# A change to a kernel

A Trainium2 kernel in Tile for eight cores. Each change is traced through the code before it is run; then its result is given, and at the end why.

## The inputs

From the reference program:

~~~python
kernel_name = 'mk_seq_preln_d1_jaxref_r8_8da034'
_drawn_inputs = setup_float32
def setup_float32(seed: int=0):
    np.random.seed(seed)
    _w = jnp.asarray
    def _L0_attn_setup():
        import jax, jax.numpy as jnp
        import numpy as np
        import math
        NUM_HEADS = 8
        EMB = 128
        HEAD_DIM = 128
        B, T = (1, 512)
        def sinusoidal_pe(T, d, dtype=jnp.float32):
            pos = jnp.arange(T, dtype=dtype)[:, None]
            inv_freq = jnp.exp(-math.log(10000.0) * jnp.arange(0, d, 2, dtype=dtype) / d)
            ang = pos * inv_freq[None, :]
            pe = jnp.zeros((T, d), dtype=dtype)
            pe = pe.at[:, 0::2].set(jnp.sin(ang))
            pe = pe.at[:, 1::2].set(jnp.cos(ang))
            return pe
        key = jax.random.key(0)
        ks = jax.random.split(key, 6)
        s = lambda fan_in: 1.0 / math.sqrt(fan_in)
        x = jax.random.normal(ks[0], (B, T, EMB), dtype=jnp.float32)
        Wq = jax.random.normal(ks[1], (EMB, NUM_HEADS * HEAD_DIM), dtype=jnp.float32) * s(EMB)
        bq = jax.random.normal(ks[2], (NUM_HEADS * HEAD_DIM,), dtype=jnp.float32) * s(EMB)
        Wkv = jax.random.normal(ks[3], (EMB, 2 * HEAD_DIM), dtype=jnp.float32) * s(EMB)
        bkv = jax.random.normal(ks[4], (2 * HEAD_DIM,), dtype=jnp.float32) * s(EMB)
        Wo = jax.random.normal(ks[5], (NUM_HEADS * HEAD_DIM, EMB), dtype=jnp.float32) * s(NUM_HEADS * HEAD_DIM)
        return {'x': x, 'Wq': Wq, 'bq': bq, 'Wkv': Wkv, 'bkv': bkv, 'Wo': Wo}
    _L0_attn_in = _L0_attn_setup()
    def _L0_ffn_setup():
        import jax, jax.numpy as jnp
        import numpy as np
        NUM_EXPERTS_TOTAL = 9
        TOP_K = 2
        key = jax.random.key(0)
        k0, k1, k2, k3, k4 = jax.random.split(key, 5)
        B, S, H, I = (2, 256, 128, 352)
        E = NUM_EXPERTS_TOTAL
        x = jax.random.normal(k0, (B, S, H), dtype=jnp.float32)
        Wr = jax.random.normal(k1, (H, E), dtype=jnp.float32) * 0.02
        Wg = jax.random.normal(k2, (E, H, I), dtype=jnp.float32) * 0.02
        Wu = jax.random.normal(k3, (E, H, I), dtype=jnp.float32) * 0.02
        Wd = jax.random.normal(k4, (E, I, H), dtype=jnp.float32) * 0.02
        return {'x': x, 'Wr': Wr, 'Wg': Wg, 'Wu': Wu, 'Wd': Wd}
    _L0_ffn_in = _L0_ffn_setup()
    _d = {'L0_attn_x': _L0_attn_in['x'], 'L0_attn_Wq': _L0_attn_in['Wq'], 'L0_attn_bq': _L0_attn_in['bq'], 'L0_attn_Wkv': _L0_attn_in['Wkv'], 'L0_attn_bkv': _L0_attn_in['bkv'], 'L0_attn_Wo': _L0_attn_in['Wo'], 'L0_ffn_Wr': _L0_ffn_in['Wr'], 'L0_ffn_Wg': _L0_ffn_in['Wg'], 'L0_ffn_Wu': _L0_ffn_in['Wu'], 'L0_ffn_Wd': _L0_ffn_in['Wd']}
    _x0 = _d['L0_attn_x']
    _d['L0_attn_x'] = jax.random.normal(jax.random.fold_in(jax.random.key(0), 1), (8, 512, 128), dtype=_x0.dtype)
    del _x0
    return _d
def setup_float32(seed=0):
    import zlib
    import numpy as np
    out = dict(_drawn_inputs(seed))
    spreads = {}
    factors = {'L0_attn_bq': 2.984,
     'L0_ffn_Wr': 8.0,
     'L0_ffn_Wg': 8.0,
     'L0_ffn_Wu': 8.0,
     'L0_ffn_Wd': 8.0}
    for name, (base, spread) in spreads.items():
        noise = np.random.default_rng([zlib.crc32(name.encode()), seed]).standard_normal(out[name].shape)
        drawn = base * np.exp(spread * noise) if base else spread * noise
        out[name] = jnp.asarray(drawn.astype(out[name].dtype))
    for name, factor in factors.items():
        out[name] = (out[name] * factor).astype(out[name].dtype)
    return out
def setup_inputs():
    return {k: jnp.asarray(v).astype(jnp.bfloat16) for k, v in setup_float32(0).items()}
~~~

## The kernel

This version passes the check below.

~~~python
import math
from contextlib import ExitStack
import numpy as np
import concourse.bass as bass
from concourse import mybir
F32 = mybir.dt.float32
BF = mybir.dt.bfloat16
FH = mybir.dt.float16
ACT = mybir.ActivationFunctionType
ALU = mybir.AluOpType
AX = mybir.AxisListType
T, E, H, NE, I = 512, 128, 8, 9, 352
NT = T // 128
SCALE = 1.0 / math.sqrt(128)
SHIFT = 6.0
ORDER = [0, 1, 2, 3]
LAG = 4
NWARM = 14
def input_shard_spec():
    return {"L0_attn_x": (("core_a", "core_b", "hbm"), None, None)}
def _pe_table():
    pos = np.arange(T, dtype=np.float64)[:, None]
    f = np.exp(-math.log(10000.0) * np.arange(0, E, 2, dtype=np.float64) / E)
    pe = np.zeros((T, E), np.float64)
    pe[:, 0::2] = np.sin(pos * f)
    pe[:, 1::2] = np.cos(pos * f)
    return np.ascontiguousarray(pe.T).astype(np.float16)
class Flow:
    def __init__(self):
        self.t = 0.0
        self.n = 0
        self.due = []
    def at(self, delay, fn, cost=0.0):
        self.n += 1
        self.due.append((self.t + delay, self.n, fn, cost))
        self.due.sort(key=lambda d: d[:2])
    def step(self):
        when, _, fn, cost = self.due.pop(0)
        fn()
        self.t += cost
    def main(self, cost, fn):
        while self.due and self.due[0][0] <= self.t:
            self.step()
        fn()
        self.t += cost
def kernel(tc, ins, outs):
    nc = tc.nc
    x, out = ins["L0_attn_x"], outs[0]
    Wq, bq, Wkv, bkv, Wo = (ins["L0_attn_" + n] for n in ("Wq", "bq", "Wkv", "bkv", "Wo"))
    Wr, Wg, Wu, Wd = (ins["L0_ffn_" + n] for n in ("Wr", "Wg", "Wu", "Wd"))
    ident_d = nc.inline_tensor(np.eye(128, dtype=np.float16), "ident")
    pe_d = nc.inline_tensor(_pe_table(), "pet")
    sel = np.zeros((128, NE, 128), np.float16)
    for e in range(NE):
        sel[e, e, :] = 1
    sel_d = nc.inline_tensor(sel, "sel")
    with ExitStack() as st:
        cp = st.enter_context(tc.sbuf_pool(name="const", bufs=1))
        sp = st.enter_context(tc.sbuf_pool(name="small", bufs=4))
        wp = st.enter_context(tc.sbuf_pool(name="work", bufs=4))
        nc.scalar.preload_act_table_set("exp_and_others")
        xt = cp.tile([128, NT, E], BF, name="xt")
        xr = x[0].rearrange("(t p) e -> p t e", p=128)
        nc.sync.dma_start(out=xt[:, 0:2], in_=xr[:, 0:2])
        nc.scalar.dma_start(out=xt[:, 2:4], in_=xr[:, 2:4])
        ident = cp.tile([128, 128], FH, name="identt")
        nc.sync.dma_start(out=ident[:], in_=ident_d[:, :])
        wkv = cp.tile([128, 256], BF, name="wkv")
        nc.scalar.dma_start(out=wkv[:], in_=Wkv[:, :])
        wq = cp.tile([128, 1024], BF, name="wq")
        nc.sync.dma_start(out=wq[:], in_=Wq[:, :])
        brow = cp.tile([10, 128], BF, name="brow")
        nc.scalar.dma_start(out=brow[0:8, :], in_=bq.rearrange("(h d) -> h d", d=128))
        nc.sync.dma_start(out=brow[8:10, :], in_=bkv.rearrange("(h d) -> h d", d=128))
        pet = cp.tile([128, T], FH, name="pett")
        nc.scalar.dma_start(out=pet[:], in_=pe_d[:, :])
        wo = cp.tile([128, H, E], BF, name="wo")
        nc.sync.dma_start(out=wo[:], in_=Wo.rearrange("(h d) e -> d h e", d=128))
        wr = cp.tile([128, NE], BF, name="wr")
        nc.sync.dma_start(out=wr[:], in_=Wr[:, :])
        wrh = cp.tile([128, NE], BF, name="wrh")
        selt = cp.tile([128, NE, 128], FH, name="selt")
        nc.sync.dma_start(out=selt[:], in_=sel_d[:, :, :])
        wg = cp.tile([128, NE, 384], BF, name="wg")
        wu = cp.tile([128, NE, 384], BF, name="wu")
        wd = cp.tile([128, NE, 3, E], BF, name="wd")
        for e0 in range(0, NE, 3):
            nc.sync.dma_start(out=wg[:, e0:e0 + 3, 0:I], in_=Wg[e0:e0 + 3].rearrange("e h i -> h e i"))
            nc.sync.dma_start(out=wu[:, e0:e0 + 3, 0:I], in_=Wu[e0:e0 + 3].rearrange("e h i -> h e i"))
        nc.sync.dma_start(out=wd[:, :, 0, :], in_=Wd[:, 0:128, :].rearrange("e i h -> i e h"))
        nc.sync.dma_start(out=wd[:, :, 1, :], in_=Wd[:, 128:256, :].rearrange("e i h -> i e h"))
        nc.sync.dma_start(out=wd[0:96, :, 2, :], in_=Wd[:, 256:352, :].rearrange("e i h -> i e h"))
        warm = cp.tile([128, 512], BF, name="warm")
        nc.vector.memset(warm[:], 0.0)
        mhalf = cp.tile([128, 4], F32, name="mhalf")
        nc.gpsimd.memset(mhalf[:], -0.5)
        vwo = cp.tile([128, NT, H, 129], FH, name="vwo")
        nc.gpsimd.memset(vwo[:, :, :, 128:129], 1.0)
        nc.gpsimd.memset(wg[:, :, I:384], 0.0)
        nc.gpsimd.memset(wu[:, :, I:384], 0.0)
        nc.gpsimd.memset(wd[96:128, :, 2, :], 0.0)
        cwT = cp.tile([128, T], FH, name="cwT")
        nc.gpsimd.memset(cwT[:], 0.0)
        def rstd(var, n):
            ve = sp.tile([128, n], F32, name="bve%d" % n)
            nc.vector.tensor_scalar(ve[:], var, 1e-5, None, op0=ALU.add)
            rs = sp.tile([128, n], F32, name="brs%d" % n)
            nc.gpsimd.tensor_tensor(rs[:], ve[:], mhalf[:, 0:n], op=ALU.pow)
            return rs
        xn = cp.tile([128, NT, E], FH, name="xn")
        xnT = cp.tile([128, T], FH, name="xnT")
        kT = cp.tile([128, T], FH, name="kT")
        vT = cp.tile([128, T], FH, name="vT")
        qT = cp.tile([128, H, T], FH, name="qT")
        bT = cp.tile([128, 10], F32, name="bT")
        identb = cp.tile([128, 128], BF, name="identb")
        x1p = cp.tile([128, NT, E], F32, name="x1p")
        x2 = cp.tile([128, NT, E], FH, name="x2")
        x2T = cp.tile([128, T], FH, name="x2T")
        lrec = cp.tile([128, NT, H], F32, name="lrec")
        cw = cp.tile([128, NT, NE], FH, name="cw")
        of = cp.tile([128, NT, E], BF, name="of")
        every = cp.tile([128, NT, 8, E], BF, name="every")
        pp = st.enter_context(tc.psum_pool(name="ps", bufs=1))
        TAGS = {"mm": 3, "po0": 1, "po1": 1, "po2": 1, "ch": 2}
        def bank(tag, name, dt=F32):
            return pp.tile([128, 512 if dt == F32 else 1024], dt, name=name, tag=tag, bufs=TAGS[tag])
        fl = Flow()
        eng = mybir.EngineType
        ms = tc.manual_schedule(engines={eng.PE, eng.Activation, eng.DVE})
        st.enter_context(ms)
        pwm = bank("mm", "pwm")
        for _ in range(NWARM):
            nc.tensor.matmul(pwm[:], warm[:, 0:128], warm[:], start=True, stop=True)
        mvs = []
        for t in range(NT):
            stt = sp.tile([128, 6], F32, name="bst")
            nc.vector.bn_stats(stt[:], xt[:, t, :])
            if t % 2 == 0:
                mv = sp.tile([128, 2, 2], F32, name="bmv")
                mvs.append(mv)
            nc.vector.bn_aggr(mv[:, t % 2, :], stt[:])
        for g in range(2):
            rs = rstd(mvs[g][:, :, 1], 2)
            for t in (2 * g, 2 * g + 1):
                nc.vector.tensor_scalar(xn[:, t, :], xt[:, t, :], mvs[g][:, t % 2, 0:1], rs[:, t % 2:t % 2 + 1],
                                        op0=ALU.subtract, op1=ALU.mult)
            pt = bank("ch", "pt", FH)
            for t in (2 * g, 2 * g + 1):
                nc.tensor.transpose(pt[:, (t % 2) * 128:(t % 2) * 128 + 128], xn[:, t, :], ident[:])
            (nc.vector.tensor_copy if g else nc.scalar.copy)(xnT[:, g * 256:(g + 1) * 256], pt[:, 0:256])
        nc.vector.tensor_copy(identb[:], ident[:])
        pb = bank("po2", "pb", BF)
        nc.tensor.transpose(pb[:, 0:10], brow[:], identb[0:10, 0:10])
        nc.vector.tensor_copy(bT[:], pb[:, 0:10])
        def kproj(tag):
            pk = bank(tag, "pk")
            nc.tensor.matmul(pk[:], wkv[:, 0:128], xnT[:], start=True, stop=True)
            nc.vector.scalar_tensor_tensor(kT[:], pk[:], bT[:, 8:9], pet[:], op0=ALU.add, op1=ALU.add)
        def vproj(tag):
            pv = bank(tag, "pv")
            nc.tensor.matmul(pv[:], wkv[:, 128:256], xnT[:], start=True, stop=True)
            nc.scalar.activation(vT[:], pv[:], ACT.Identity, bias=bT[:, 9:10])
        def qproj(h, tag):
            pq = bank(tag, "pq")
            if h % 2 == 1:
                nc.tensor.matmul(pq[:], wq[:, h * 128:(h + 1) * 128], xnT[:], start=True, stop=True)
                nc.vector.scalar_tensor_tensor(qT[:, h, :], pq[:], bT[:, h:h + 1], pet[:], op0=ALU.add, op1=ALU.add)
            else:
                nc.tensor.matmul(pq[:], ident[:], pet[:], start=True, stop=False)
                nc.tensor.matmul(pq[:], wq[:, h * 128:(h + 1) * 128], xnT[:], start=False, stop=True)
                nc.scalar.activation(qT[:, h, :], pq[:], ACT.Identity, bias=bT[:, h:h + 1])
        def vwoproj(t, hh, tag, on_act):
            pw = bank(tag, "pw")
            nc.tensor.matmul(pw[:], vT[:, t * 128:(t + 1) * 128],
                             wo[:, hh * 4:hh * 4 + 4, :].rearrange("p h e -> p (h e)"), start=True, stop=True)
            (nc.scalar.copy if on_act else nc.vector.tensor_copy)(
                vwo[:, t, hh * 4:hh * 4 + 4, 0:128], pw[:].rearrange("p (h e) -> p h e", e=128))
        pTs, pos = {}, {}
        def score(i, hh, kt):
            ps = bank("mm", "ps")
            pT = wp.tile([128, 4, 128], FH, name="pT", bufs=9)
            pTs[i, hh, kt] = pT
            nc.tensor.matmul(ps[:], kT[:, kt * 128:(kt + 1) * 128],
                             qT[:, hh * 4:hh * 4 + 4, i * 128:(i + 1) * 128], start=True, stop=True)
            nc.scalar.activation(pT[:].rearrange("p h q -> p (h q)"), ps[:], ACT.Exp, bias=-SHIFT, scale=SCALE)
            if kt == i:
                nc.gpsimd.affine_select(pT[:], pT[:], pattern=[[0, 4], [1, 128]], compare_op=ALU.is_ge,
                                        fill=0.0, base=0, channel_multiplier=-1)
        def pv(i, hh, kt, first, last):
            if i not in pos:
                pos[i] = [bank("po%d" % b, "po%d" % b) for b in range(3)]
            po, pT = pos[i], pTs.pop((i, hh, kt))
            for h in range(hh * 4, hh * 4 + 4):
                c = (h % 3) * 129
                nc.tensor.matmul(po[h // 3][:, c:c + 129], pT[:, h - hh * 4, :], vwo[:, kt, h, :],
                                 start=(first and h % 3 == 0), stop=last, skip_group_check=True)
        oscs = {}
        def norm(i, b, n, on_act=False):
            if i not in oscs:
                oscs[i] = wp.tile([128, H, E], FH, name="osc", bufs=2)
            v = pos[i][b][:, 0:387].rearrange("p (h c) -> p h c", c=129)[:, 0:n, :]
            nc.vector.reciprocal(lrec[:, i, b * 3:b * 3 + n], v[:, :, 128])
            if on_act:
                for h in range(n):
                    nc.scalar.activation(oscs[i][:, b * 3 + h, :], v[:, h, 0:128], ACT.Copy,
                                         scale=lrec[:, i, b * 3 + h:b * 3 + h + 1])
            else:
                nc.vector.tensor_tensor(oscs[i][:, b * 3:b * 3 + n, :], v[:, :, 0:128],
                                        lrec[:, i, b * 3:b * 3 + n].unsqueeze(2).to_broadcast([128, n, 128]), op=ALU.mult)
        chained, active = set(), set()
        def chain(i):
            q = slice(i * 128, (i + 1) * 128)
            S = {}
            def headsum():
                if len(active) == 2:
                    return fl.at(0.3, headsum, 0.6)
                active.add(i)
                ch = bank("ch", "ch")
                px = S["px"] = ch[:, 0:128]
                S["pt"] = ch[:, 128:192].bitcast(FH)
                S["pl"] = ch[:, 192:192 + NE]
                S["pc"] = ch[0:NE, 256:320].bitcast(FH)
                nc.tensor.matmul(px, identb[:], xt[:, i, :], start=True, stop=False)
                for h in range(H):
                    nc.tensor.matmul(px, ident[:], oscs[i][:, h, :], start=False, stop=(h == H - 1))
                fl.at(0.7, stats)
                fl.at(0.8, lambda: nc.scalar.copy(x1p[:, i, :], px))
            def stats():
                stt = sp.tile([128, 6], F32, name="bst")
                nc.vector.bn_stats(stt[:], S["px"])
                mv = S["mv"] = sp.tile([128, 2], F32, name="bmv2")
                nc.vector.bn_aggr(mv[:], stt[:])
                S["rs"] = rstd(mv[:, 1:2], 1)
                fl.at(1.4, normx)
            def normx():
                nc.vector.tensor_scalar(x2[:, i, :], S["px"], S["mv"][:, 0:1], S["rs"][:],
                                        op0=ALU.subtract, op1=ALU.mult)
                fl.at(0.7, tr, 0.07)
            def tr():
                nc.tensor.transpose(S["pt"], x2[:, i, :], ident[:])
                fl.at(0.2, trc)
            def trc():
                nc.vector.tensor_copy(x2T[:, q], S["pt"])
                fl.at(0.5, logits, 0.02)
            def logits():
                nc.tensor.matmul(S["pl"], x2T[:, q], wrh[:], start=True, stop=True)
                fl.at(0.2, top2)
            def top2():
                pl = S["pl"]
                mx = S["mx"] = sp.tile([128, 8], F32, name="mx")
                nc.vector.max(mx[:], pl)
                th = S["th"] = sp.tile([128, 1], F32, name="th")
                nc.scalar.activation(th[:], mx[:, 1:2], ACT.Tanh, scale=-1.0, bias=mx[:, 0:1])
                m2 = S["m2"] = sp.tile([128, NE], F32, name="m2")
                nc.vector.tensor_scalar(m2[:], pl, mx[:, 1:2], 0.5, op0=ALU.is_ge, op1=ALU.mult)
                m1 = S["m1"] = sp.tile([128, NE], F32, name="m1")
                nc.vector.scalar_tensor_tensor(m1[:], pl, mx[:, 0:1], m2[:], op0=ALU.is_ge, op1=ALU.subtract)
                fl.at(0.6, weights)
            def weights():
                nc.vector.scalar_tensor_tensor(cw[:, i, :], S["m1"][:], S["th"][:], S["m2"][:], op0=ALU.mult, op1=ALU.add)
                fl.at(0.5, cwt, 0.07)
            def cwt():
                nc.tensor.transpose(S["pc"], cw[:, i, :], ident[:])
                fl.at(0.2, cwc)
            def cwc():
                nc.vector.tensor_copy(cwT[0:NE, q], S["pc"])
                chained.add(i)
                active.remove(i)
            fl.at(2.0, headsum, 0.6)
        units = []
        for i in ORDER:
            for hh in range(2):
                s = [(i, hh, kt) for kt in range(i, -1, -1)]
                units.append((s, s if i == 0 else [s[1], s[0]] + s[2:]))
        S = [u for s, _ in units for u in s]
        S.insert(3, S.pop(1))
        P = []
        for _, p in units:
            for n, u in enumerate(p):
                P.append((u, n == 0, n == len(p) - 1))
        def emit_pv():
            (i, hh, kt), first, last = P.pop(0)
            fl.main(0.53, lambda: pv(i, hh, kt, first, last))
            if last:
                if hh == 0:
                    fl.at(0.15, lambda: norm(i, 0, 3))
                else:
                    fl.at(0.15, lambda: (norm(i, 1, 3), norm(i, 2, 2, i in (1, 2))))
                    chain(i)
        def emit_s():
            if S:
                u = S.pop(0)
                fl.main(0.263, lambda: score(*u))
        xss, hds, pouts = {}, {}, {}
        gb = [0]
        def bcast(i, e0):
            if e0 == 0:
                xss[i] = wp.tile([128, NE, 128], FH, name="xs", bufs=2)
            pbc = bank("mm", "pbc")
            for e in range(e0, e0 + 3):
                nc.tensor.matmul(pbc[:, (e - e0) * 128:(e - e0 + 1) * 128], selt[:, e, :], cwT[:, i * 128:(i + 1) * 128],
                                 start=(e == e0), stop=True, skip_group_check=True)
            fl.at(0.35, lambda: nc.vector.tensor_tensor(
                xss[i][:, e0:e0 + 3, :], pbc[:, 0:384].rearrange("p (e t) -> p e t", t=128),
                x2T[:, i * 128:(i + 1) * 128].unsqueeze(1).to_broadcast([128, 3, 128]), op=ALU.mult))
        kproj("mm")
        qproj(0, "po0")
        qproj(1, "mm")
        qproj(2, "po1")
        qproj(3, "po2")
        vproj("ch")
        emit_s()
        vwoproj(0, 0, "ch", False)
        qproj(4, "po0")
        emit_s()
        qproj(5, "po1")
        qproj(6, "po2")
        emit_s()
        vwoproj(0, 1, "ch", True)
        qproj(7, "ch")
        emit_s()
        rest = [(t, hh) for t in range(1, NT) for hh in range(2)]
        while P:
            if rest:
                t, hh = rest.pop(0)
                vwoproj(t, hh, "ch", hh)
                if t == 2 and hh == 1:
                    nc.vector.tensor_scalar(wrh[:], wr[:], 0.5, None, op0=ALU.mult)
            emit_s()
            emit_pv()
            if P and P[0][0] in ((3, 1, 2), (3, 1, 1), (3, 1, 0)):
                while ORDER[0] not in chained:
                    fl.step()
                e0 = (2 - P[0][0][2]) * 3
                fl.main(0.2, lambda: bcast(ORDER[0], e0))
        nc.scalar.preload_act_table_set("silu_and_others")
        def gateup(i, e):
            pg = bank("po%d" % (gb[0] % 2) if gb[0] else "mm", "pg")
            gb[0] += 1
            pu = bank("mm", "pu")
            for c in range(3):
                nc.tensor.matmul(pg[:, c * 128:(c + 1) * 128], wg[:, e, c * 128:(c + 1) * 128], x2T[:, i * 128:(i + 1) * 128],
                                 start=(c == 0), stop=True, skip_group_check=True)
            for c in range(3):
                nc.tensor.matmul(pu[:, c * 128:(c + 1) * 128], wu[:, e, c * 128:(c + 1) * 128], xss[i][:, e, :],
                                 start=(c == 0), stop=True, skip_group_check=True)
            sg = wp.tile([128, 384], BF, name="sg", bufs=6)
            nc.scalar.activation(sg[:], pg[:, 0:384], ACT.Silu)
            hd = hds[i, e] = wp.tile([128, 384], BF, name="hd", bufs=7)
            if e % 4 == 1:
                uc = wp.tile([128, 384], BF, name="uc")
                nc.scalar.copy(uc[:], pu[:, 0:384])
                nc.gpsimd.tensor_tensor(hd[:], sg[:], uc[:], op=ALU.mult)
            else:
                fl.at(0.9, lambda: nc.vector.tensor_mul(hd[:], sg[:], pu[:, 0:384]))
        def down(i, e):
            k = ORDER.index(i)
            if e == 0:
                while k % 2 and len(active) == 2:
                    fl.step()
                pouts[i] = bank("ch" if k % 2 else "po2", "pout")
            hd = hds.pop((i, e))
            po = pouts[i][:, 0:128]
            for c in range(3):
                nc.tensor.matmul(po, hd[:, c * 128:(c + 1) * 128], wd[:, e, c, :],
                                 start=(e == 0 and c == 0), stop=(e == NE - 1 and c == 2), skip_group_check=True)
            if e == NE - 1:
                fl.at(0.3, lambda: done(i, k, po))
        def done(i, k, po):
            nc.vector.tensor_add(of[:, i, :], po, x1p[:, i, :])
            cc.remote_dma_broadcast_einops(every[:, i], of[:, i, :], remote_sem=cc.sems[k], repeat="R p f -> S p R f")
        with tc.collective(replica_groups=[list(range(8))], shared_outs=[every[:]], sems=NT) as cc:
            steps = [(i, e) for i in ORDER for e in range(NE)]
            for n in range(len(steps) + LAG):
                if n < len(steps):
                    i, e = steps[n]
                    k = ORDER.index(i)
                    fl.main(0.4, lambda: gateup(i, e))
                    if k + 1 < NT and e >= 5 and e < 8:
                        while ORDER[k + 1] not in chained:
                            fl.step()
                        fl.main(0.2, lambda: bcast(ORDER[k + 1], (e - 5) * 3))
                if n >= LAG:
                    fl.main(0.2, lambda: down(*steps[n - LAG]))
            while fl.due:
                fl.step()
            for k, i in enumerate(ORDER):
                cc.wait_inc(cc.sems[k], 16, acquire=[every[:, i]])
                nc.sync.dma_start(out=out[:, i * 128:(i + 1) * 128, :].rearrange("r p e -> p r e"), in_=every[:, i])
~~~

## The check

Each version is built for the chip and then run in the instruction-level simulator with its race detector on. The run must end, and the outputs must be finite and agree with the reference within bounds. A version can fail by a data race, a semaphore race, a deadlock, NaN or inf, wrong values, a read of memory that it has not written, or a refusal by the build. The simulator fills memory that was never written with NaN and refuses most reads of bytes that still belong to an earlier tile. Tile gives a tile its slot at its first write; tiles of one tag take their slots in the order in which the code first writes them, while other ready work may be reordered; a deadlock over slots is found when the kernel is built. The race detector takes semaphore waits and drains, with what follows from them, as order. Queue order serves between TensorE's matmuls and transposes, except in the row-tile case below; on another engine it does not order a compute instruction's write after an earlier compute instruction's read, whatever the distance. It also counts as data races, when nothing orders them, two engines on one PSUM bank and 32-partition quadrant, reads included; two matmuls from different row tiles of one tiling mode into one bank and quadrant; and two Pool instructions in which different Q7 cores both read or both write the same 16 partitions, the cores being counted from each operand's start partition. A wait on an engine's compute instruction covers its earlier compute instructions. Most reads of SBUF or PSUM bytes last written under another tensor's name are refused, padding included.

## Change 1, to the kernel above

~~~diff
--- before.py
+++ after.py
@@ -15,7 +15,7 @@
 SHIFT = 6.0
 ORDER = [0, 1, 2, 3]
 LAG = 4
-NWARM = 14
+NWARM = 10
 def input_shard_spec():
     return {"L0_attn_x": (("core_a", "core_b", "hbm"), None, None)}
 def _pe_table():
@@ -95,12 +95,12 @@
         mhalf = cp.tile([128, 4], F32, name="mhalf")
         nc.gpsimd.memset(mhalf[:], -0.5)
         vwo = cp.tile([128, NT, H, 129], FH, name="vwo")
-        nc.gpsimd.memset(vwo[:, :, :, 128:129], 1.0)
-        nc.gpsimd.memset(wg[:, :, I:384], 0.0)
-        nc.gpsimd.memset(wu[:, :, I:384], 0.0)
-        nc.gpsimd.memset(wd[96:128, :, 2, :], 0.0)
+        nc.vector.memset(vwo[:, :, :, 128:129], 1.0)
+        nc.vector.memset(wg[:, :, I:384], 0.0)
+        nc.vector.memset(wu[:, :, I:384], 0.0)
+        nc.vector.memset(wd[96:128, :, 2, :], 0.0)
         cwT = cp.tile([128, T], FH, name="cwT")
-        nc.gpsimd.memset(cwT[:], 0.0)
+        nc.vector.memset(cwT[:], 0.0)
         def rstd(var, n):
             ve = sp.tile([128, n], F32, name="bve%d" % n)
             nc.vector.tensor_scalar(ve[:], var, 1e-5, None, op0=ALU.add)
@@ -132,26 +132,32 @@
         pwm = bank("mm", "pwm")
         for _ in range(NWARM):
             nc.tensor.matmul(pwm[:], warm[:, 0:128], warm[:], start=True, stop=True)
-        mvs = []
-        for t in range(NT):
-            stt = sp.tile([128, 6], F32, name="bst")
-            nc.vector.bn_stats(stt[:], xt[:, t, :])
-            if t % 2 == 0:
-                mv = sp.tile([128, 2, 2], F32, name="bmv")
-                mvs.append(mv)
-            nc.vector.bn_aggr(mv[:, t % 2, :], stt[:])
-        for g in range(2):
-            rs = rstd(mvs[g][:, :, 1], 2)
-            for t in (2 * g, 2 * g + 1):
-                nc.vector.tensor_scalar(xn[:, t, :], xt[:, t, :], mvs[g][:, t % 2, 0:1], rs[:, t % 2:t % 2 + 1],
+        def ln1_stats(g):
+            mv = sp.tile([128, 2, 2], F32, name="bmv")
+            sts = [sp.tile([128, 6], F32, name="bst") for _ in range(2)]
+            for j in range(2):
+                nc.vector.bn_stats(sts[j][:], xt[:, 2 * g + j, :])
+            for j in range(2):
+                nc.vector.bn_aggr(mv[:, j, :], sts[j][:])
+            return mv, rstd(mv[:, :, 1], 2)
+        def ln1_norm(g, mv, rs):
+            for j in range(2):
+                nc.vector.tensor_scalar(xn[:, 2 * g + j, :], xt[:, 2 * g + j, :], mv[:, j, 0:1], rs[:, j:j + 1],
                                         op0=ALU.subtract, op1=ALU.mult)
             pt = bank("ch", "pt", FH)
-            for t in (2 * g, 2 * g + 1):
-                nc.tensor.transpose(pt[:, (t % 2) * 128:(t % 2) * 128 + 128], xn[:, t, :], ident[:])
-            (nc.vector.tensor_copy if g else nc.scalar.copy)(xnT[:, g * 256:(g + 1) * 256], pt[:, 0:256])
-        nc.vector.tensor_copy(identb[:], ident[:])
-        pb = bank("po2", "pb", BF)
-        nc.tensor.transpose(pb[:, 0:10], brow[:], identb[0:10, 0:10])
+            for j in range(2):
+                nc.tensor.transpose(pt[:, j * 128:(j + 1) * 128], xn[:, 2 * g + j, :], ident[:])
+            if g == 0:
+                nc.scalar.copy(xnT[:, 0:256], pt[:, 0:256])
+                nc.vector.tensor_copy(identb[:], ident[:])
+                pb = bank("po2", "pb", BF)
+                nc.tensor.transpose(pb[:, 0:10], brow[:], identb[0:10, 0:10])
+                return pb
+            nc.vector.tensor_copy(xnT[:, 256:512], pt[:, 0:256])
+        st0 = ln1_stats(0)
+        st1 = ln1_stats(1)
+        pb = ln1_norm(0, *st0)
+        ln1_norm(1, *st1)
         nc.vector.tensor_copy(bT[:], pb[:, 0:10])
         def kproj(tag):
             pk = bank(tag, "pk")
@@ -160,10 +166,10 @@
         def vproj(tag):
             pv = bank(tag, "pv")
             nc.tensor.matmul(pv[:], wkv[:, 128:256], xnT[:], start=True, stop=True)
-            nc.scalar.activation(vT[:], pv[:], ACT.Identity, bias=bT[:, 9:10])
+            nc.vector.tensor_scalar(vT[:], pv[:], bT[:, 9:10], None, op0=ALU.add)
         def qproj(h, tag):
             pq = bank(tag, "pq")
-            if h % 2 == 1:
+            if h in (1, 4, 6):
                 nc.tensor.matmul(pq[:], wq[:, h * 128:(h + 1) * 128], xnT[:], start=True, stop=True)
                 nc.vector.scalar_tensor_tensor(qT[:, h, :], pq[:], bT[:, h:h + 1], pet[:], op0=ALU.add, op1=ALU.add)
             else:
@@ -196,18 +202,21 @@
                 nc.tensor.matmul(po[h // 3][:, c:c + 129], pT[:, h - hh * 4, :], vwo[:, kt, h, :],
                                  start=(first and h % 3 == 0), stop=last, skip_group_check=True)
         oscs = {}
-        def norm(i, b, n, on_act=False):
+        def norm(i, parts, on_act=()):
             if i not in oscs:
                 oscs[i] = wp.tile([128, H, E], FH, name="osc", bufs=2)
-            v = pos[i][b][:, 0:387].rearrange("p (h c) -> p h c", c=129)[:, 0:n, :]
-            nc.vector.reciprocal(lrec[:, i, b * 3:b * 3 + n], v[:, :, 128])
-            if on_act:
-                for h in range(n):
-                    nc.scalar.activation(oscs[i][:, b * 3 + h, :], v[:, h, 0:128], ACT.Copy,
-                                         scale=lrec[:, i, b * 3 + h:b * 3 + h + 1])
-            else:
-                nc.vector.tensor_tensor(oscs[i][:, b * 3:b * 3 + n, :], v[:, :, 0:128],
-                                        lrec[:, i, b * 3:b * 3 + n].unsqueeze(2).to_broadcast([128, n, 128]), op=ALU.mult)
+            v = [pos[i][b][:, 0:387].rearrange("p (h c) -> p h c", c=129)[:, 0:min(3, H - 3 * b), :] for b in range(3)]
+            for b in parts:
+                nc.vector.reciprocal(lrec[:, i, b * 3:b * 3 + v[b].shape[1]], v[b][:, :, 128])
+            for b in parts:
+                n = v[b].shape[1]
+                if b in on_act:
+                    for h in range(n):
+                        nc.scalar.activation(oscs[i][:, b * 3 + h, :], v[b][:, h, 0:128], ACT.Copy,
+                                             scale=lrec[:, i, b * 3 + h:b * 3 + h + 1])
+                else:
+                    nc.vector.tensor_tensor(oscs[i][:, b * 3:b * 3 + n, :], v[b][:, :, 0:128],
+                                            lrec[:, i, b * 3:b * 3 + n].unsqueeze(2).to_broadcast([128, n, 128]), op=ALU.mult)
         chained, active = set(), set()
         def chain(i):
             q = slice(i * 128, (i + 1) * 128)
@@ -229,10 +238,15 @@
             def stats():
                 stt = sp.tile([128, 6], F32, name="bst")
                 nc.vector.bn_stats(stt[:], S["px"])
+                S["stt"] = stt
+                fl.at(0.25, aggr)
+            def aggr():
                 mv = S["mv"] = sp.tile([128, 2], F32, name="bmv2")
-                nc.vector.bn_aggr(mv[:], stt[:])
-                S["rs"] = rstd(mv[:, 1:2], 1)
-                fl.at(1.4, normx)
+                nc.vector.bn_aggr(mv[:], S["stt"][:])
+                fl.at(0.2, eps)
+            def eps():
+                S["rs"] = rstd(S["mv"][:, 1:2], 1)
+                fl.at(1.0, normx)
             def normx():
                 nc.vector.tensor_scalar(x2[:, i, :], S["px"], S["mv"][:, 0:1], S["rs"][:],
                                         op0=ALU.subtract, op1=ALU.mult)
@@ -251,12 +265,18 @@
                 mx = S["mx"] = sp.tile([128, 8], F32, name="mx")
                 nc.vector.max(mx[:], pl)
                 th = S["th"] = sp.tile([128, 1], F32, name="th")
-                nc.scalar.activation(th[:], mx[:, 1:2], ACT.Tanh, scale=-1.0, bias=mx[:, 0:1])
+                fl.at(0.2, ranks)
+            def ranks():
+                pl, mx = S["pl"], S["mx"]
+                nc.scalar.activation(S["th"][:], mx[:, 1:2], ACT.Tanh, scale=-1.0, bias=mx[:, 0:1])
                 m2 = S["m2"] = sp.tile([128, NE], F32, name="m2")
                 nc.vector.tensor_scalar(m2[:], pl, mx[:, 1:2], 0.5, op0=ALU.is_ge, op1=ALU.mult)
+                fl.at(0.25, ranks2)
+            def ranks2():
+                pl, mx, m2 = S["pl"], S["mx"], S["m2"]
                 m1 = S["m1"] = sp.tile([128, NE], F32, name="m1")
                 nc.vector.scalar_tensor_tensor(m1[:], pl, mx[:, 0:1], m2[:], op0=ALU.is_ge, op1=ALU.subtract)
-                fl.at(0.6, weights)
+                fl.at(0.25, weights)
             def weights():
                 nc.vector.scalar_tensor_tensor(cw[:, i, :], S["m1"][:], S["th"][:], S["m2"][:], op0=ALU.mult, op1=ALU.add)
                 fl.at(0.5, cwt, 0.07)
@@ -284,9 +304,9 @@
             fl.main(0.53, lambda: pv(i, hh, kt, first, last))
             if last:
                 if hh == 0:
-                    fl.at(0.15, lambda: norm(i, 0, 3))
+                    fl.at(0.15, lambda: norm(i, (0,)))
                 else:
-                    fl.at(0.15, lambda: (norm(i, 1, 3), norm(i, 2, 2, i in (1, 2))))
+                    fl.at(0.15, lambda: norm(i, (1, 2), (2,) if i in (1, 2) else ()))
                     chain(i)
         def emit_s():
             if S:
@@ -313,20 +333,22 @@
         emit_s()
         vwoproj(0, 0, "ch", False)
         qproj(4, "po0")
+        qproj(5, "po1")
         emit_s()
-        qproj(5, "po1")
         qproj(6, "po2")
-        emit_s()
-        vwoproj(0, 1, "ch", True)
         qproj(7, "ch")
         emit_s()
-        rest = [(t, hh) for t in range(1, NT) for hh in range(2)]
+        vwoproj(0, 1, "ch", False)
+        emit_s()
+        vw = {0: (1, 0, False), 1: (1, 1, True), 3: (2, 0, True), 4: (2, 1, False), 8: (3, 0, True), 10: (3, 1, False)}
+        npv = 0
         while P:
-            if rest:
-                t, hh = rest.pop(0)
-                vwoproj(t, hh, "ch", hh)
-                if t == 2 and hh == 1:
-                    nc.vector.tensor_scalar(wrh[:], wr[:], 0.5, None, op0=ALU.mult)
+            if npv in vw:
+                t, hh, on_act = vw[npv]
+                vwoproj(t, hh, "ch", on_act)
+            if npv == 7:
+                nc.vector.tensor_scalar(wrh[:], wr[:], 0.5, None, op0=ALU.mult)
+            npv += 1
             emit_s()
             emit_pv()
             if P and P[0][0] in ((3, 1, 2), (3, 1, 1), (3, 1, 0)):
~~~

### Trace

1. Hunks, in the diff's order.
 - `NWARM` goes from 14 to 10: fewer matmuls into `pwm`, tag `mm`.
 - Five memsets (`vwo`, `wg`, `wu`, `wd[96:128]`, `cwT`) go from Pool to Vector.
 - The first layer norm becomes `ln1_stats` and `ln1_norm`. Tags `bst`, `bmv`, `bve2`, `brs2`, `ch` (`pt`) and `po2` (`pb`, now made at g=0).
 - `vproj` evacuates on Vector, and `qproj` uses Vector for heads 1, 4 and 6.
 - `norm` takes a list of banks; reciprocals come first, then the scalings.
 - `chain` splits `stats` into `stats`, `aggr`, `eps`, and `top2` into `top2`, `ranks`, `ranks2`.
 - The prologue order changes. The six later `vwoproj` calls, tag `ch`, move from iterations 0 to 5 to iterations 0, 1, 3, 4, 8 and 10. `wrh` is written at iteration 7.

2. Warm matmuls: each has `start=True, stop=True` on a result nobody reads, so the count carries no data.

3. Memsets: Vector may write SBUF, and `wd[96:128]` starts on a quadrant. Each region still gets its bytes from a memset or a DMA: columns `I:384` against `0:I`, rows 96 to 127 against 0 to 95. All five precede every reader in the code, and each has one output and no input, so the two-input hang rule does not apply.

4. Layer norm: does any slot get tight? `bst` is written four times with 4 bufs, `bmv` twice, `pt` twice with `ch` at 2. `pb` is written after `identb` is copied, and `bT` is copied from `pb` after the g=1 work. `pb` holds `po2` until that copy, and the next `po2` tile is `qproj(3,"po2")`, later in the code. `xnT` gets columns 0:256 and 256:512 before `kproj`. This closes.

5. `vproj` on Vector: one PSUM tensor input and one `[128,1]` fp32 pointer `bT[:, 9:10]` in SBUF, output fp16 in SBUF. The Trainium skill's PSUM page allows one tensor input from PSUM, so the operands are legal. `qproj` 4 and 6 use the form that heads 1, 3, 5 and 7 already had, and `ident` plus `pet` is accumulated for the others. Values are equal.

6. Prologue order. `S` after `S.insert(3, S.pop(1))` begins (0,0,0), (1,0,1), (1,0,0), (0,1,0). The first three need heads 0 to 3, written by `qproj` 0 to 3. The fourth needs heads 4 to 7 and is emitted after `qproj(7,"ch")`. Closed.

7. Is `vwo[t]` written before `pv` reads it? `P` by iteration: 3 is (1,0,1), 5 is (1,1,1), 7 is (2,0,2), 10 is (2,1,2), 13 is (3,0,3), 17 is (3,1,3). The producers run at iterations 0, 1, 3, 4, 8 and 10, each ahead of its first reader; iteration 10 even needs (2,1) from iteration 4. No read precedes its write.

8. `norm`: `min(3, H - 3 * b)` gives 3, 3, 2, matching the old widths. `lrec` is written before each scaling. Same values.

9. Split chain: `S["stt"]`, `S["mv"]`, `S["rs"]`, `S["th"]`, `S["m2"]` are each set in an earlier closure of the same chain. `th` is first written in `ranks`. Dependences hold.

10. Tag `ch` has two slots. A chain's `ch` tile lives from `headsum` to `cwc`, and `headsum` limits chains to two with `if len(active) == 2`. `vwoproj` has no such guard. Can a moved `vwoproj` arrive while both slots are held? The flow clock can be run by hand. Four `emit_s` calls give t = 1.052; each iteration adds 0.263 and 0.53.
 - Iteration 0 ends at 1.845. Iteration 1 ends at 2.638 with (0,1,0) last, so `chain(0)` puts `headsum` at 4.638.
 - Iterations 2, 3 and 4 end at 3.431, 4.224 and 5.017. At iteration 4 the checks are made at 4.224 and 4.487, before 4.638.
 - Iteration 5: at 5.017 `headsum` 0 runs, `active` = {0}, t = 5.617; `stats` is due 5.717. The score takes t to 5.88, `stats` and the `x1p` copy run (`aggr` due 6.13), pv ends at 6.41. (1,1,1) is last, so `headsum` 1 is due at 8.41.

11. Continuing.
 - Iteration 6: at 6.41 `aggr` runs, `eps` due 6.61. At 6.673 `eps` runs, `normx` due 7.673. End 7.203.
 - Iteration 7: `wrh` is written, before any `logits`. End 7.996.
 - Iteration 8: `vwoproj(3,0,"ch",True)`. Only chain 0 holds a slot; the other was freed by the copy of (2,1). The tile fits. At 7.996 `normx` runs, `tr` due 8.696. At 8.259 nothing is due. End 8.789.
 - Iteration 9: at 8.789 `headsum` 1 (8.41) runs. `len(active)` is 1, so it takes the second slot, and `active` = {0, 1}, t = 9.389. `tr` 0 runs, t = 9.459, `trc` due 9.589. Score ends at 9.722. Then `stats` 1 runs (`aggr` due 9.972), and `trc` 0 runs (`logits` due 10.222). pv ends at 10.252.

12. Iteration 10: `if npv in vw` fires before any `fl.main`, so nothing more of either chain has been emitted. `vwoproj(3, 1, "ch", False)` writes `pw` with `nc.tensor.matmul(pw[:], ...)`. Both `ch` slots belong to chains 0 and 1. Chain 0 still needs `logits`, `top2`, `cwt`, `cwc` on its tile; chain 1 needs everything from `aggr` on, with `normx` reading `S["px"]`.

13. Could those later instructions run first and free a slot? `tc.manual_schedule(engines={eng.PE, eng.Activation, eng.DVE})` sets PE's order as the code gives it. `logits` of chain 0 is a PE matmul coded after the `pw` matmul. The `pw` matmul waits for a slot; the slot waits for `cwc`; `cwc` waits for `cwt` and `logits`, behind `pw` on PE. That is a cycle. In the earlier version the six calls ended at iteration 5, at t = 5.017, before `headsum` 0 was emitted.

14. Later places: `down` keeps its own guard on `active`, and `bcast` uses `mm`. Neither changes the cycle, and neither is reached first.

15. Weighing: operands, values and read-before-write all close. The one fault is the third claimant of tag `ch` at iteration 10, fixed by the deterministic flow clock and so the same on every build. It should be met when slots are given out, before anything is simulated. Forecast: a slot deadlock at the build, with `pw` of (3,1) waiting on tiles of chains 0 and 1.

Verdict before the run: it deadlocks (chance of passing: 4 in 100).

### Result

The version deadlocked.

~~~text
concourse.bass_interp.DeadlockException: Deadlock detected!
Tile pw_438 (needed by I-439, InstMatmult from kernel.py::181) is waiting for a slot of tag 'ch' of pool 'ps' (bufs=2); all of that tag's slots are held by ch_346, ch_412.
If the tiles on a line above must be live at the same time, raise bufs= for their tag or give some of them another tag.
Core 0, ins I-440, InstTensorCopy from kernel.py::183 deadlocked waiting for instruction I-439, InstMatmult from kernel.py::181 to complete in instruction I-440
Core 0, ins I-442, InstBNStatsAggregate from kernel.py::245 deadlocked waiting for instruction I-440, InstTensorCopy from kernel.py::183 to start in instruction I-442
Core 0, ins I-443, InstMatmult from kernel.py::261 deadlocked waiting for instruction I-439, InstMatmult from kernel.py::181 to start in instruction I-443
Core 0, ins I-446, InstMatmult from kernel.py::190 deadlocked waiting for instruction I-443, InstMatmult from kernel.py::261 to start in instruction I-446
Core 0, ins I-447, InstActivation from kernel.py::192 deadlocked waiting for instruction I-446, InstMatmult from kernel.py::190 to complete in instruction I-447
Core 0, ins I-449, InstTensorScalarPtr from kernel.py::106 deadlocked waiting for instruction I-442, InstBNStatsAggregate from kernel.py::245 to complete in instruction I-449
Core 0, ins I-451, InstTensorTensor from kernel.py::108 deadlocked waiting for instruction I-449, InstTensorScalarPtr from kernel.py::106 to complete in instruction I-451
Core 0, ins I-453, InstMax from kernel.py::266 deadlocked waiting for instruction I-443, InstMatmult from kernel.py::261 to complete in instruction I-453
Core 0, ins I-453, InstMax from kernel.py::266 deadlocked waiting for instruction I-449, InstTensorScalarPtr from kernel.py::106 to start in instruction I-453
Core 0, ins I-455, InstMatmult from kernel.py::202 deadlocked waiting for instruction I-446,
~~~

## Trying a fix

Steps 12 and 13 found this fault. `pw_438`, first written by matmul I-439, is the tile of `vwoproj(3, 1)`; `ch_346` and `ch_412` belong to chains 0 and 1, and I-443 is the `logits` matmul. The repair must place that projection before `headsum` 1; key 9 does.

~~~diff
--- before.py
+++ after.py
@@ -341,5 +341,5 @@
         vwoproj(0, 1, "ch", False)
         emit_s()
-        vw = {0: (1, 0, False), 1: (1, 1, True), 3: (2, 0, True), 4: (2, 1, False), 8: (3, 0, True), 10: (3, 1, False)}
+        vw = {0: (1, 0, False), 1: (1, 1, True), 3: (2, 0, True), 4: (2, 1, False), 8: (3, 0, True), 9: (3, 1, False)}
         npv = 0
         while P:
~~~

At iteration 9 the projection precedes `emit_s`, whose `fl.main` emits `headsum` 1. Only chain 0 holds `ch`; the copy of (3,0) frees the other slot, and the copy of (3,1) frees it again for chain 1. The flow clock does not move, and (3,1,3) at iteration 17 still finds its data. The later `pout` comes after `headsum` 3. A second fault hidden by the build's stop is the remaining risk, and a small one. Chance of passing: 92 in 100.

The patched version passed the check.

The run confirms that key 9 lets the build and the simulation finish with the other hunks kept; the version was not run on a chip. It cures the fault by giving up one iteration of the projection's delay; chain 1's `ch` tile now waits for the copy of (3,1). "The repair must place that projection before `headsum` 1" is too strong: a tag with a free slot would also serve. `vwoproj` still has no guard on `active`. No hunk was tested alone.

## Why change 1 failed

Tile gives a slot at a tile's first write, and `manual_schedule` fixes the order of PE, Activation and DVE. When every slot of the tag is held, a first write deadlocks if each instruction that could free one is queued behind it, directly or through what that instruction waits for.

In the first kernel the six calls ended at iteration 5, before `headsum` 0 was emitted, so none of them was coded while a chain held a `ch` slot.

On a chip. The build stops while the instructions are being ordered, so no program exists and nothing reaches a chip.

The trace in hindsight. Steps 10 to 13 decided it and hold: the hand-run flow clock put both chains on `ch` at iteration 10. Recounting gives the same times, 5.017, 8.789 and 10.252, and the same `P` and `S` orders.

Step 13 follows the PE cycle through `logits`. The message also lists a DVE branch, chain 1's `aggr` behind the `pw` copy, which step 12 touches when it says that chain 1 needs everything from `aggr` on. The pass of the patched version, with one key changed, supports the closures in steps 2 to 9 under the checker. No second fault showed.

To carry over. When a change delays a tile's first write under a hand-fixed engine order, run the emission clock to that write and count the live tiles of its tag; if all slots are held, check whether the instructions that free one, or any that they depend on, are queued behind that write or behind an instruction that waits for it.
